# A change to a kernel

A Trainium2 kernel in raw Bass. Each change is traced through the code before it is run; then its result is given, and at the end why.

## The inputs

From the reference program:

~~~python
kernel_name = 'mk_conv_preact_d2_conv_nchw192_cf5e6d'
~~~

The reference program's inputs, by name, type and shape:

~~~text
x: float32 [16, 192, 56, 56]
L0_conv_Wk: float32 [192, 192]
L0_conv_Wv: float32 [192, 192]
L0_conv_Wr: float32 [192, 192]
L0_conv_Wo: float32 [192, 192]
L0_conv_ln_g: float32 [192]
L0_conv_ln_b: float32 [192]
L0_conv_w_decay: float32 [192]
L0_conv_u: float32 [192]
L1_conv_g1: float32 [192]
L1_conv_b1: float32 [192]
L1_conv_g2: float32 [192]
L1_conv_b2: float32 [192]
L1_conv_W_in_x: float32 [384, 192]
L1_conv_W_in_z: float32 [384, 192]
L1_conv_conv_w_f: float32 [384, 4]
L1_conv_conv_b_f: float32 [384]
L1_conv_W_xproj_f: float32 [44, 384]
L1_conv_W_dt_f: float32 [384, 12]
L1_conv_dt_bias_f: float32 [384]
L1_conv_A_log_f: float32 [384, 16]
L1_conv_D_f: float32 [384]
L1_conv_conv_w_b: float32 [384, 4]
L1_conv_conv_b_b: float32 [384]
L1_conv_W_xproj_b: float32 [44, 384]
L1_conv_W_dt_b: float32 [384, 12]
L1_conv_dt_bias_b: float32 [384]
L1_conv_A_log_b: float32 [384, 16]
L1_conv_D_b: float32 [384]
L1_conv_W_out: float32 [192, 384]
L1_conv_b_out: float32 [192]
~~~

## The kernel

This version passes the check below. Parts that the changes do not touch are left out, as marked.

~~~python
from contextlib import ExitStack
import concourse.bass as bass
from concourse import mybir
F32 = mybir.dt.float32
ALU = mybir.AluOpType
ACT = mybir.ActivationFunctionType
B, C, L = 16, 192, 3136
CP, CJ = 96, 2
T, NC = 448, 7
EJ = 3
NS = 16
R = 12
CLAMP = 30.0
NI = 2 * NC
NP = NS // 2
PER = EJ * NP
Q = NI * PER
CHUNK = [(0, c) for c in range(NC)] + [(1, c) for c in reversed(range(NC))]
T1 = T + 1
W2 = 2 * T + 1
ON_VECTOR = [[0, 1, 0, 1, 0, 1, 0, 1]] * 3
NV = [0]
for _q in range(Q):
    NV.append(NV[-1] + ON_VECTOR[_q // NP % EJ][_q % NP])
AHEAD, LAG = 2, 2
NB, NH, NPR = 3, 3, 4
NXC, NDT, NDU, NR2 = 5, 3, 3, 3
DECAY, DUBANK, YBANK, WBANK = (0, 2), 4, 5, (6, 7)
class Waits:
    def __init__(self, e):
        self.e, self.at = e, {}
    def wait_ge(self, sem, value):
        if value > self.at.get(sem.num, 0):
            self.e.wait_ge(sem, value)
            self.at[sem.num] = value
def ch(c):
    return slice(c * T, (c + 1) * T)
def rev(ap, s):
    return ap[:, ::-1] if s else ap
def side_schedule():
    pe, act, dve, pool, sp = [], [], [], [], []
    def conv(i, e, t):
        if (i, e) == (0, 0):
            dve.append((t, "cd", i, e))
        else:
            pe.append((t, "cv", i, e))
        act.extend([(t + 1.9, "c1", i, e), (t + 2.6, "c2", i, e), (t + 3.2, "c3", i, e), (t + 3.9, "c4", i, e)])
        dve.append((t + 4.6, "xc", i, e))
    def step_size(i, e, t):
        pe.append((t, "t", i, e))
        act.extend([(t + 1, "t1", i, e), (t + 2, "t2", i, e), (t + 2.6, "t3", i, e)])
        dve.append((t + 2.9, "td", i, e))
        pool.append((t + 3.9, "du", i, e))
        pe.append((max(NP * (EJ * i + e) - 2, t + 4.5), "dp", i, e))
        o = max(t + 3.4, NP * (EJ * i + e - 2) - 0.5 if i else t)
        sp.extend([(o, "dd", i, e), (o + 0.02, "de", i, e), (t + 5 if i or e else o + 0.01, "ud", i, e)])
    def project(i, t, u, v):
        pe.append((t, "xp", i, 0))
        act.append((t + v, "p1", i, 0))
        sp.append((t + 1.5, "cw", i, 0))
        for e in range(EJ):
            step_size(i, e, t + u[e] if i or not e else (-1.9, 1)[e - 1])
        for G in range(4):
            r = PER * i - NP + 2 * G if i else -100
            if i:
                sp.extend([(max(r + 1, t + 2), "bl", i, G), (max(r + 3, t + 2.1), "cl", i, G)])
            else:
                sp.extend([(t + (5.3 if G else 2) + G, "bl", i, G), (t + 5.9 + G, "cl", i, G)])
    def gate(i, e, t):
        pe.append((t, "z", i, e))
        act.extend([(t + 2, "z1", i, e), (t + 2.7, "z2", i, e), (t + 3.3, "z3", i, e), (t + 4, "z4", i, e)])
        pool.append((t + 4.8, "g", i, e))
# ... lines 73 to 136 left out
    def __init__(self, plan):
        self.plan, self.next = plan, 0
    def due(self, g):
        while self.next < len(self.plan) and self.plan[self.next][0] < g + 1:
            self.next += 1
            yield self.plan[self.next - 1][1:]
def program(nc, d):
    with ExitStack() as ctx:
        build(nc, d, ctx)
def build(nc, d, ctx):
    def sb(name, shape, dt=F32):
        return ctx.enter_context(nc.sbuf_tensor(name, shape, dt))
    def sem(name):
        return ctx.enter_context(nc.semaphore(name))
# ... lines 151 to 184 left out
    ps = ctx.enter_context(nc.psum_tensor("ps", [128, 8, 512], F32))
    s_ld = [sem(f"x_loaded{c}") for c in range(NC)]
    s_last = sem("last_x_stored")
    cd = nc.dram_tensor("bc_rows", (2, 2 * NS, T), F32, kind="Internal").ap()
    nd = nc.dram_tensor("x_normed", (NC, CP, CJ, T), F32, kind="Internal").ap()
    xd = nc.dram_tensor("x_projected", (NC + 1, 128, EJ, T), F32, kind="Internal").ap()
    dd = nc.dram_tensor("taps", (2, 128, EJ, 4, 128), F32, kind="Internal").ap()
    yd = nc.dram_tensor("y_forward", (NC, 128, EJ, T), F32, kind="Internal").ap()
    def x_of(x, b):
        return x[bass.ds(b, 1)].rearrange("o (j p) n -> p (o j) n", p=CP)
# ... lines 195 to 210 left out
    class Norm:
        def __init__(self, ph, banks):
            self.v, self.t, self.a = sem(ph + "_stat_vec"), sem(ph + "_stat_sum"), sem(ph + "_stat_exp")
            self.pm, self.pv = (ps[0:CP, b, 0:CJ] for b in banks)
        def vector(self, e, w, base):
            w.wait_ge(self.t, 1)
            e.tensor_tensor(gs[:, 0, :], mv[:, :, 0], self.pm, ALU.subtract).then_inc(self.v, 1)
            w.wait_ge(self.v, base + 1)
            e.tensor_tensor(gs[:, 1, :], gs[:, 0, :], gs[:, 0, :], ALU.mult).then_inc(self.v, 1)
            w.wait_ge(self.v, base + 2)
            e.tensor_tensor(gs[:, 2, :], mv[:, :, 1], gs[:, 1, :], ALU.add).then_inc(self.v, 1)
            w.wait_ge(self.t, 2)
            e.tensor_scalar(gs[:, 3, :], self.pv, 1e-5, None, ALU.add, ALU.bypass).then_inc(self.v, 1)
            w.wait_ge(self.a, 2)
            e.scalar_tensor_tensor(gs[:, 5, :], self.pm, -1.0, gs[:, 4, :], ALU.mult, ALU.mult).then_inc(self.v, 1)
            return base + 5
        def tensor(self, e, w, base):
            w.wait_ge(self.v, base)
            e.matmul(self.pm, grp[:, :], mv[:, :, 0], start=True, stop=True).then_inc(self.t, 1)
            w.wait_ge(self.v, base + 3)
            e.matmul(self.pv, grp[:, :], gs[:, 2, :], start=True, stop=True).then_inc(self.t, 1)
        def scalar(self, e, w, base):
            w.wait_ge(self.v, base + 4)
            e.activation(gs[:, 3, :], gs[:, 3, :], ACT.Ln).then_inc(self.a, 1)
            w.wait_ge(self.a, 1)
            e.activation(gs[:, 4, :], gs[:, 3, :], ACT.Exp, scale=-0.5).then_inc(self.a, 1)
    b_v0, b_t0, b_a0, b_ws, b_bm, b_bi, b_k = (sem("b_" + k) for k in (
        "stat_vec", "stat_sum", "stat_exp", "scaled", "bias_sum", "bias", "k"))
    KB = 4
    def chunk_of(c):
        return x1[:, :, ch(c)] if c else x0[:, :, :]
    def product(e, b, m, s, t):
        f, r = chunk_of(s), chunk_of(NC - 1 - s)
        o = C * m
        for i in range(CJ):
            last = dict(start=i == 0, stop=i == 1)
            if t == 0:
                k = e.matmul(ps[:, b, 0:T], ws[:, i, o:o + 128], f[:, i, :], **last)
            if t == 1:
                k = e.matmul(ps[:, b, 0:T], ws[:, i, o:o + 128], rev(r[:, i, :], 1), **last)
            if t == 2:
                e.matmul(ps[0:64, b, 0:T], ws[:, i, o + 128:o + C], f[:, i, :], **last)
                k = e.matmul(ps[64:128, b, 0:T], ws[:, i, o + 128:o + C], rev(r[:, i, :], 1), **last)
        return k
    class Before:
        def __init__(self, e, w):
            self.e, self.w = e, w
        def merge(self):
            for j in range(CJ):
                self.e.bn_aggr(mv[:, j, :], st[:, j, :, :].rearrange("p a b -> p (a b)")).then_inc(b_v0, 1)
        def mean(self, b):
            self.w.wait_ge(b_v0, 2)
            return self.e.matmul(ps[0:CP, b, 0:CJ], grp[:, :], mv[:, :, 0], start=True, stop=True)
        def centre(self, b):
            self.e.tensor_tensor(gs[:, 0, :], mv[:, :, 0], ps[0:CP, b, 0:CJ], ALU.subtract).then_inc(b_v0, 1)
        def square(self):
            self.w.wait_ge(b_v0, 3)
            self.e.activation(gs[:, 1, :], gs[:, 0, :], ACT.Square).then_inc(b_a0, 1)
        def variance(self, b):
            self.w.wait_ge(b_a0, 1)
            self.e.matmul(ps[0:CP, b, CJ:2 * CJ], grp[:, :], mv[:, :, 1], start=True, stop=False)
            self.e.matmul(ps[0:CP, b, CJ:2 * CJ], grp[:, :], gs[:, 1, :], start=False, stop=True).then_inc(b_t0, 1)
        def root(self, b):
            e, w = self.e, self.w
            w.wait_ge(b_t0, 1)
            e.activation(gs[:, 3, :], ps[0:CP, b, CJ:2 * CJ], ACT.Ln, bias=eps[0:CP, :]).then_inc(b_a0, 1)
            w.wait_ge(b_a0, 2)
            e.activation(gs[:, 4, :], gs[:, 3, :], ACT.Exp, scale=-0.5).then_inc(b_a0, 1)
        def scaled(self):
            self.w.wait_ge(b_a0, 3)
            for i in range(CJ):
                self.e.activation(ws[:, i, :], w0[:, i, :], ACT.Copy, scale=gs[:, 4, i:i + 1]).then_inc(b_ws, 1)
        def shift(self, b):
            e, w = self.e, self.w
            w.wait_ge(b_a0, 3)
            e.scalar_tensor_tensor(gs[:, 5, :], ps[0:CP, b, 0:CJ], -1.0, gs[:, 4, :], ALU.mult, ALU.mult).then_inc(b_v0, 1)
# ... lines 287 to 301 left out
        def biases(self, b):
            e = self.e
            self.w.wait_ge(b_bm, 1)
            e.activation(bi[:, 0:2], ps[:, b, 2 * CJ:2 * CJ + 2], ACT.Copy).then_inc(b_bi, 1)
            return e.activation(bi[:, 2:4], ps[:, b, 2 * CJ + 2:2 * CJ + 4], ACT.Identity, bias=CLAMP)
        def first_keys(self):
            self.w.wait_ge(b_ws, 2)
            self.w.wait_ge(s_ld[0], 16)
            product(self.e, KB, 0, 0, 0).then_inc(b_k, 1)
    with nc.Block() as blk:
        @blk.sync
        def _(e):
            for dst, src in loads:
                e.dma_start(dst[:], src).then_inc(s_w, 16)
            for c in range(NC):
                e.dma_start(chunk_of(c), x_of(d["x"], 0)[:, :, ch(c)]).then_inc(s_ld[c], 16)
            e.dma_start(x1[:, :, ch(0)], x_of(d["x"], 0)[:, :, ch(0)]).then_inc(s_last, 16)
            e.wait_ge(s_wz, 1)
            e.dma_start(xd[NC][:, :, 0:3], zero[:, :, :]).then_inc(s_wd, 16)
            for k, s in enumerate((1, 0)):
                e.wait_ge(s_wg, k + 1)
                e.dma_start(dd[s], diag[:, :, :, :]).then_inc(s_wd, 16)
                e.wait_ge(s_wd, 16 * (k + 2))
# ... lines 325 to 339 left out
        def _(e):
# ... lines 341 to 343 left out
            e.wait_ge(s_wv, 1)
            e.tensor_tensor(wuv[:, :, 3], wuv[:, :, 2], wuv[:, :, 1], ALU.add).then_inc(s_wv, 1)
            e.wait_ge(s_wv, 2)
            e.tensor_scalar(wuv[:, :, 3], wuv[:, :, 3], 40.0, None, ALU.min, ALU.bypass).then_inc(s_wv, 1)
            e.wait_ge(s_we, 4)
            e.tensor_scalar(wuv[:, :, 3], wuv[:, :, 3], -1.0, None, ALU.add, ALU.bypass)
            e.wait_ge(s_wb, 8)
            e.tensor_copy(outb[:, :], ps[0:CP, 0, 0:CJ])
            e.tensor_copy(bxz[:, 0, :], ps[:, 1, 0:EJ])
            e.tensor_copy(bxz[:, 1, :], ps[:, 2, 0:EJ])
            e.tensor_scalar(bxz[:, 2, :], ps[:, 2, 0:EJ], CLAMP, None, ALU.add, ALU.bypass)
            for j in range(CJ):
                e.tensor_scalar(wo[j][:, :], wo[j][:, :], lnv[:, 0, j:j + 1], -1.0, ALU.mult, ALU.mult)
# ... lines 357 to 360 left out
            for s in range(2):
                e.tensor_scalar(Am[s][:, :, :], Am[s][:, :, :], -1.0, None, ALU.mult, ALU.bypass)
                e.tensor_scalar(vece[s][:, 3, :], vece[s][:, 0, :], CLAMP, None, ALU.add, ALU.bypass)
                for j in range(EJ):
                    e.tensor_scalar(skipd[:, s, j, :], ident[:, :], vece[s][:, 2, j:j + 1], None, ALU.mult, ALU.bypass)
# ... lines 366 to 369 left out
                for j in range(EJ):
                    for k in range(4):
                        m = e.tensor_scalar(diag[:, j, k, :], ident[:, :], tap[:, s, 4 * j + k:4 * j + k + 1], None,
                                            ALU.mult, ALU.bypass)
                m.then_inc(s_wg, 1)
            for c in range(NC):
                e.wait_ge(s_ld[c], 16)
                for j in range(CJ):
                    e.bn_stats(st[:, j, c, :], chunk_of(c)[:, j, :]).then_inc(s_ws, 1)
            e.wait_ge(s_ws, 2 * NC)
            p = Before(e, e)
            p.merge()
            e.wait_ge(s_wm, 1)
            p.centre(3)
            p.shift(3)
        @blk.tensor
        def _(e):
            e.wait_ge(s_w, all_w)
            for o in range(CJ):
                e.matmul(ps[0:CP, 0, o:o + 1], wo[0][:, o * CP:(o + 1) * CP], lnv[:, 1, 0:1], start=True, stop=False)
                e.matmul(ps[0:CP, 0, o:o + 1], wo[1][0:64, o * CP:(o + 1) * CP], lnv[0:64, 1, 1:2], start=False,
                         stop=True).then_inc(s_wb, 1)
            for i, (wt, b) in enumerate(((wx, 1), (wz, 3))):
                for o in range(EJ):
                    for j in range(CJ):
                        m = e.matmul(ps[:, 1 + i, o:o + 1], wt[:, j, o * 128:(o + 1) * 128], vec1[:, b, j:j + 1],
                                     start=j == 0, stop=j == 1)
                    m.then_inc(s_wb, 1)
            p = Before(e, e)
            p.mean(3).then_inc(s_wm, 1)
            p.variance(3)
            p.bias(3)
            p.first_keys()
    at = [0]
    def take(*shape, parts=128, phase=None):
        if phase is not None:
            at[0] += (phase - at[0]) % 4
        n = 1
        for s in shape:
            n *= s
        o = at[0]
        at[0] += n
        assert at[0] <= arena_n, at[0]
        v = arena[0:parts, o:o + n]
        if len(shape) == 2:
            v = v.rearrange("p (a b) -> p a b", a=shape[0])
        elif len(shape) == 3:
            v = v.rearrange("p (a b c) -> p a b c", a=shape[0], b=shape[1])
        return v
    NU = 3 * NC
    MID = NC // 2
    CLOSE = [(MID, MID)] + [(s, c) for s in range(MID + 1, NC) for c in (s, NC - 1 - s)]
    GATES = [(0, MID), (2, MID)]
    for _s in range(MID + 1, NC):
        GATES += [(0, _s), (0, NC - 1 - _s), (2, _s)]
    at[0] = 0
    ys = take(NU, T)
    sw = take(MID + 1, T)
    sg = take(len(GATES), T, phase=2)
    Ot = take(6, T1 + 3, phase=1)[:, :, 0:T1]
    s1 = take(2, T1)
    bq = take(3, 2 * T1)
    kk = take(2, T, phase=0)
    dn = take(3, 2 * T, phase=0)
    rc = take(2, T, phase=2)
    tn = take(2, T, phase=2)
    sq = take(4, T)
    tt = take(8, T, parts=CP, phase=2)
    rd = take(4, T)
    b_ag, b_in = (sem("b_" + k) for k in ("aggr", "init"))
    b_v, b_kv, b_o, b_ed, b_s2, b_s1, b_eb, b_ea = (sem("b_" + k) for k in
                                                         ("v", "kcopy", "max", "edge", "db", "da", "eb", "ea"))
    b_bv, b_sc, b_dn, b_ca, b_ln, b_iv, b_tn, b_nw, b_y = (sem("b_" + k) for k in
                                                           ("bv", "scan", "dennum", "carry", "ln", "inv", "newt",
                                                            "newton", "y"))
    b_r, b_r1, b_r2, b_r3, b_rg = (sem("b_" + k) for k in ("recept", "rrelu", "rexp", "rln", "gate"))
    b_ha, b_h, b_mn, b_hc, b_sq, b_vr, b_rl, b_rs, b_hn, b_op, b_xo = (
        sem("b_" + k) for k in ("hadd", "h", "mean", "cent", "sq", "var", "rln2", "rsq", "hn", "out", "x"))
    b_hx, b_hv = sem("b_hadd_v"), sem("b_h_v")
    b_xb, b_t, b_xa = sem("b_x_biased"), sem("b_out_scaled"), sem("b_x_added")
    s_sw = [sem(f"y_swapped{s}") for s in range(MID + 1)]
    sems0 = [b_v0, b_t0, b_a0, s_last, b_ag, b_in, b_ws, b_bm, b_bi, b_k, b_v, b_kv, b_o, b_ed, b_s2, b_s1, b_eb, b_ea, b_bv,
             b_sc, b_dn, b_ca, b_ln, b_iv, b_tn, b_nw, b_y, b_r, b_r1, b_r2, b_r3, b_rg, b_ha, b_h, b_mn, b_hc, b_sq,
             b_vr, b_rl, b_rs, b_hn, b_op, b_xo, b_hx, b_hv, b_xb, b_t, b_xa, *s_sw, *s_ld]
    VB, JB = 5, (6, 7)
    def atile(u):
        b = 2 * (u % 2)
        return ps[:, b:b + 2, :].rearrange("p a b -> p (a b)")[:, 0:2 * T1]
    def seg(ap):
        return ap.rearrange("p (a b) -> p a b", a=2)[:, :, 1:T1]
    def both(ap):
        return ap.rearrange("p (a b) -> p a b", a=2)
    def late(n):
        s, c = CLOSE[n]
        f = int(c != s)
        return slice(64 * f, 64 * f + 64), f
    LAST = [(n, k) for m in (3, 5) for k in range(2) for n in (m, m + 1)]
    def nth(n, k):
        if n > 2:
            return 6 + LAST.index((n, k))
        return 2 + 2 * k + n - 1 if n else k
    BANKS = {MID: (JB, JB, JB), MID + 1: (JB, JB, (2, 3)), MID + 2: ((KB, VB), JB, JB),
             MID + 3: ((0, 1), (2, 3), (2, 3))}
    def stat(n):
        return ps[:, BANKS[CLOSE[n][0]][0][n % 2], 0:T]
    def half_out(n, k):
        return ps[0:CP, BANKS[CLOSE[n][0]][1 + k][n % 2], 0:T]
    HPOOL = [(MID, 0), (MID, 2), (MID + 1, 0), (MID + 1, 1), (MID + 1, 2), (MID + 2, 0), (MID + 2, 1), (MID + 2, 2),
             (MID + 3, 2)]
    HDVE = [(MID + 3, 0), (MID + 3, 1)]
    def both_ways(s, t):
        c = NC - 1 - s
        n = 0 if s == MID else 2 + 3 * (s - MID - 1)
        if t == 0:
            return ys[:, 3 * s, :], rev(ys[:, 3 * c + 1, :], 1), n, 3 * s + 1 + (s == MID)
        if t == 1:
            return ys[:, 3 * c, :], rev(ys[:, 3 * s + 1, :], 1), n + 1, 3 * s + 2
        return ys[:, 3 * s + 2, :], rev(sw[:, c, :], 1), n + (1 if s == MID else 2), 3 * s + 3
    def gated(w, s):
        w.wait_ge(b_h, HPOOL.index((s, 2)) + 1)
        if s == MID + 3:
            w.wait_ge(b_hv, len(HDVE))
    def plan0():
        pe, act, dve, pool = [], [], [], []
        for m in range(len(GATES)):
            t = 1 + 1.2 * m
            pe.append((t, "r", m, 0))
            act += [(t + 0.7, "r1", m, 0), (t + 1.2, "r2", m, 0)]
        for s, t in HPOOL:
            pool.append((3 * s + 3.6 + (t or s == MID), "h", s, t))
        for s, t in HDVE:
            dve.append((23.6 + 0.01 * t, "h", s, t))
        rounds = {
            MID: dict(mA=14.4, mM=15.2, hc=15.6, sq=15.8, vr=16, rs=16.5, hn=17, o0=17.2, o1=17.9, x0=17.8, x1=18.4),
            MID + 1: dict(mA=18.6, mM=18.7, hc=19.4, sq=19.6, vr=19.7, rs=20.2, hn=20.6, o0=20.8, o1=21.5, x0=23.5, x1=23.77),
            MID + 2: dict(mA=21.2, mM=21.3, hc=22.6, sq=22.8, vr=22.5, rs=23.0, o0=23.3, o1=23.8),
            MID + 3: dict(mA=23.5, mM=23.6, hc=23.81, sq=23.9, vr=24.2, rs=24.3, o0=24.3, o1=24.5)}
        for n, (s, c) in enumerate(CLOSE):
            r = {k: v + 0.001 * n for k, v in rounds[s].items()}
            if n % 2 or not n:
                pe += [(r["mA"], "mA", n, 0), (r["mM"], "mM", n, 0), (r["vr"], "vr", n, 0), (r["o0"], "o", n, 0),
                       (r["o1"], "o", n, 1)]
            dve.append((r["hc"], "hc", n, 0))
            act += [(r["sq"], "sq", n, 0), (r["rs"], "rs", n, 0)]
            if n < 3:
                dve += [(r["hn"], "hn", n, 0), (r["x0"], "xo", n, 0), (r["x1"] + 0.03 * n, "xo", n, 1)]
        for m, (n, k) in enumerate(LAST):
            act.append((23.1 + 0.01 * m, "xb", n, k))
            dve += [((23.7, 24.2, 24.3, 24.4)[m // 2], "t", n, k), ((23.9, 24.25, 24.35, 24.45)[m // 2], "bn", n, k)]
            pool.append((24.1 + 0.1 * m, "xa", n, k))
        return [sorted(p, key=lambda a: a[0]) for p in (pe, act, dve, pool)]
    plan0_pe, plan0_act, plan0_dve, plan0_pool = plan0()
    ROUNDS = 3 * NC + 12
    def layer0_vector(e):
        w = Waits(e)
        for k in range(3):
            e.memset(Ot[:, 2 * k, 0:1], -1e38).then_inc(b_in, 1)
            e.memset(bq[:, k, 0:T1 + 1:T1], 0.0).then_inc(b_in, 1)
        for k in range(2):
            e.memset(s1[:, k, 0:1], -1e38).then_inc(b_in, 1)
        steps = Steps(plan0_dve)
        def side(g):
            for name, n, k in steps.due(g):
                if name == "h":
                    i = HDVE.index((n, k))
                    a, b, m, units = both_ways(n, k)
                    w.wait_ge(b_y, units)
                    w.wait_ge(b_rg, m + 1)
                    e.tensor_tensor(a, a, b, ALU.add).then_inc(b_hx, 1)
                    w.wait_ge(b_hx, i + 1)
                    e.tensor_tensor(a, a, sg[:, m, :], ALU.mult).then_inc(b_hv, 1)
                    continue
                s, c = CLOSE[n]
                late_rows, f = late(n)
                o = stat(n)
                ha, hm = ys[:, 3 * c, :], ys[late_rows, 3 * s + 2, :]
                if name == "hc":
                    w.wait_ge(b_mn, n + 1)
                    e.tensor_tensor(ha, ha, o, ALU.subtract).then_inc(b_hc, 1)
                    e.tensor_tensor(hm, hm, rev(o[late_rows, :], f), ALU.subtract).then_inc(b_hc, 1)
                if name == "hn":
                    w.wait_ge(b_rs, n + 1)
                    e.tensor_tensor(ha, ha, o, ALU.mult).then_inc(b_hn, 1)
                    e.tensor_tensor(hm, hm, rev(o[late_rows, :], f), ALU.mult).then_inc(b_hn, 1)
                if name == "xo":
                    x = x1[:, k, ch(c)]
                    w.wait_ge(b_op, nth(n, k) + 1)
                    e.scalar_tensor_tensor(x, half_out(n, k), outb[:, k:k + 1], x, ALU.add, ALU.add).then_inc(b_xo, 1)
                    w.wait_ge(b_xo, nth(n, k) + 1)
                    e.bn_stats(st[:, k, c, :], x).then_inc(b_ag, 1)
                if name == "t":
                    w.wait_ge(b_op, nth(n, k) + 1)
                    w.wait_ge(b_rs, n + 1)
                    e.tensor_tensor(tt[:, LAST.index((n, k)), :], half_out(n, k), rd[0:CP, n - 3, :], ALU.mult).then_inc(b_t, 1)
                if name == "bn":
                    w.wait_ge(b_xa, LAST.index((n, k)) + 1)
                    e.bn_stats(st[:, k, c, :], x1[:, k, ch(c)]).then_inc(b_ag, 1)
        for U in range(ROUNDS):
            if U < NU:
                s, t = divmod(U, 3)
                w.wait_ge(b_kv, U + 1)
                w.wait_ge(b_o, U - 2)
                w.wait_ge(b_s1, U - 5)
                w.wait_ge(b_ed, U - 5)
                h = t // 2
                e.tensor_tensor_scan(Ot[:, 2 * t + s % 2, 1:T1], wuv[:, h, 2:3].to_broadcast([128, T]),
                                     kk[:, U % 2, :], Ot[:, 2 * t + 1 - s % 2, T:T1] if s else -1e38, ALU.add,
                                     ALU.max).then_inc(b_o, 1)
            u = U - 2
            if 0 <= u < NU:
                w.wait_ge(b_sc, u + 1)
                w.wait_ge(b_ca, min(u, NU - 4) + 1)
                w.wait_ge(b_y, u - 2)
                e.scalar_tensor_tensor(both(dn[:, u % 3, :]), seg(bq[:, u % 3, :]), wuv[:, u % 3 // 2, 3:4],
                                       seg(atile(u)), ALU.mult, ALU.add).then_inc(b_dn, 1)
            side(U - 0.5)
            u = U - 1
            if 0 <= u < NU:
                w.wait_ge(b_eb, u + 1)
                w.wait_ge(b_v, u + 1)
                w.wait_ge(b_bi, 1)
                e.scalar_tensor_tensor(bq[:, u % 3, T1 + 1:2 * T1], ps[:, VB, 0:T], bi[:, u % 3 // 2:u % 3 // 2 + 1],
                                       bq[:, u % 3, 1:T1], ALU.add, ALU.mult).then_inc(b_bv, 1)
            u = U - 3
            if 0 <= u < NU:
                t = tn[:, u % 2, :]
                w.wait_ge(b_tn, u + 1)
                e.scalar_tensor_tensor(t, t, 2.0, rc[:, u % 2, :], ALU.subtract, ALU.mult).then_inc(b_nw, 1)
            u = U - 1
            if 0 <= u < NU:
                w.wait_ge(b_ea, u + 1)
                w.wait_ge(b_bv, u + 1)
                w.wait_ge(b_ca, u - 2)
                w.wait_ge(b_in, 8)
                e.tensor_tensor_scan(atile(u), atile(u), bq[:, u % 3, :], 0.0, ALU.mult, ALU.add).then_inc(b_sc, 1)
            side(U)
        w.wait_ge(b_ag, 2 * NC)
        for j in range(CJ):
            e.bn_aggr(mv[:, j, :], st[:, j, :, :].rearrange("p a b -> p (a b)"))
    def busy(e, n, b):
        for _ in range(n):
            e.matmul(ps[:, b, 0:3 * 128], ident[:, :], skipd[:, 0, :, :].rearrange("p a b -> p (a b)"), start=True, stop=True)
    def layer0_tensor(e):
        w = Waits(e)
        def keys(u):
            w.wait_ge(b_kv, u)
            product(e, KB, 0, *divmod(u, 3)).then_inc(b_k, 1)
        steps = Steps(plan0_pe)
        def side(g):
            for name, n, k in steps.due(g):
                if name == "r":
                    t, s = GATES[n]
                    w.wait_ge(b_bi, 1)
                    w.wait_ge(b_rg, n - 1)
                    product(e, JB[n % 2], 2, s, t).then_inc(b_r, 1)
                    continue
                two = (n, n + 1) if n else (n,)
                s = CLOSE[n][0]
                if name == "mA":
                    w.wait_ge(b_rg, len(GATES))
                    if s < MID + 3:
                        w.wait_ge(b_h, HPOOL.index((s, 1 if s > MID else 0)) + 1)
                    if s == MID + 1:
                        w.wait_ge(b_xo, nth(0, 1) + 1)
                    if s == MID + 2:
                        w.wait_ge(b_kv, NU)
                        w.wait_ge(b_bv, NU)
                    if s == MID + 3:
                        w.wait_ge(b_hv, len(HDVE))
                        w.wait_ge(b_dn, NU)
                    for m in two:
                        e.matmul(stat(m), ones[:, :], ys[:, 3 * CLOSE[m][1], :], start=True, stop=False)
                if name == "mM":
                    gated(w, s)
                    for m in two:
                        rows, f = late(m)
                        e.matmul(stat(m), ones[rows, :], rev(ys[rows, 3 * s + 2, :], f), start=False,
                                 stop=True).then_inc(b_mn, 1)
                if name == "vr":
                    for m in two:
                        w.wait_ge(b_sq, 2 * m + 1)
                        e.matmul(stat(m), ones[:, :], sq[:, 2 * (m % 2), :], start=True, stop=False)
                    for m in two:
                        rows, f = late(m)
                        w.wait_ge(b_sq, 2 * m + 2)
                        e.matmul(stat(m), ones[rows, :], rev(sq[rows, 2 * (m % 2) + 1, :], f), start=False,
                                 stop=True).then_inc(b_vr, 1)
                if name == "o":
                    for m in two:
                        if s < MID + 2:
                            w.wait_ge(b_hn, 2 * m + 2)
                        else:
                            w.wait_ge(b_hc, 2 * m + 2)
                        if s == MID and k:
                            w.wait_ge(b_xo, nth(0, 0) + 1)
                        if s == MID + 1 and k:
                            w.wait_ge(b_dn, NU - 1)
                        if s == MID + 2 and not k:
                            w.wait_ge(b_xo, nth(m - 2, 0) + 1)
                        if s == MID + 3 and not k:
                            w.wait_ge(b_xo, nth(m - 4, 1) + 1)
                        if s >= MID + 2 and k:
                            w.wait_ge(b_t, LAST.index((m, 0)) + 1)
                        e.matmul(half_out(m, k), wo[0][:, k * CP:(k + 1) * CP], ys[:, 3 * CLOSE[m][1], :],
                                 start=True, stop=False)
                    for m in two:
                        rows, f = late(m)
                        e.matmul(half_out(m, k), wo[1][rows, k * CP:(k + 1) * CP], rev(ys[rows, 3 * s + 2, :], f),
                                 start=False, stop=True).then_inc(b_op, 1)
        for U in range(ROUNDS):
            if U + 1 < NU:
                keys(U + 1)
            side(U - 0.5)
            if U < NU:
                w.wait_ge(b_bv, U)
                product(e, VB, 1, *divmod(U, 3)).then_inc(b_v, 1)
            side(U)
        w.wait_ge(b_rs, 5)
        busy(e, 6, KB)
    def layer0_scalar(e):
        w = Waits(e)
        def copy(u):
            w.wait_ge(b_k, u + 1)
            w.wait_ge(b_s2, u - 1)
            e.activation(kk[:, u % 2, :], ps[:, KB, 0:T], ACT.Copy).then_inc(b_kv, 1)
        steps = Steps(plan0_act)
        def side(g):
            for name, n, k in steps.due(g):
                o = ps[:, JB[n % 2], 0:T] if name in ("r1", "r2") else stat(n)
                if name == "r1":
                    w.wait_ge(b_r, n + 1)
                    e.activation(o, o, ACT.Relu, bias=bi[:, 2 + GATES[n][0] // 2:3 + GATES[n][0] // 2]).then_inc(b_r1, 1)
                    w.wait_ge(b_r1, n + 1)
                    e.activation(o, o, ACT.Exp, scale=-1.0, bias=CLAMP).then_inc(b_r2, 1)
                if name == "r2":
                    w.wait_ge(b_r2, n + 1)
                    e.activation(o, o, ACT.Ln, bias=1.0).then_inc(b_r3, 1)
                    w.wait_ge(b_r3, n + 1)
                    e.activation(sg[:, n, :], o, ACT.Exp, scale=-1.0, bias=half[:, :]).then_inc(b_rg, 1)
                if name in ("sq", "rs"):
                    s, c = CLOSE[n]
                    rows, f = late(n)
                if name == "sq":
                    w.wait_ge(b_hc, 2 * n + 2)
                    w.wait_ge(b_vr, n - 1)
                    e.activation(sq[:, 2 * (n % 2), :], ys[:, 3 * c, :], ACT.Square).then_inc(b_sq, 1)
                    e.activation(sq[rows, 2 * (n % 2) + 1, :], ys[rows, 3 * s + 2, :], ACT.Square).then_inc(b_sq, 1)
                if name == "xb":
                    c = CLOSE[n][1]
                    w.wait_ge(b_v, NU)
                    w.wait_ge(s_last, 16)
                    e.activation(x1[:, k, ch(c)], chunk_of(c)[:, k, :], ACT.Identity, bias=outb[:, k:k + 1]).then_inc(b_xb, 1)
                if name == "rs":
                    w.wait_ge(b_vr, n + 1)
                    e.activation(o, o, ACT.Ln, bias=eps[:, :]).then_inc(b_rl, 1)
                    w.wait_ge(b_rl, n + 1)
                    e.activation(rd[:, n - 3, :] if n > 2 else o, o, ACT.Exp, scale=-0.5).then_inc(b_rs, 1)
        copy(0)
        for U in range(ROUNDS):
            if U + 1 < NU:
                copy(U + 1)
            u = U - 2
            if 0 <= u < NU:
                w.wait_ge(b_dn, u + 1)
                w.wait_ge(b_nw, u - 1)
                e.activation(rc[:, u % 2, :], dn[:, u % 3, 0:T], ACT.Ln).then_inc(b_ln, 1)
                w.wait_ge(b_ln, u + 1)
                e.activation(rc[:, u % 2, :], rc[:, u % 2, :], ACT.Exp, scale=-1.0).then_inc(b_iv, 1)
            side(U - 0.5)
            if U < NU:
                s, t = divmod(U, 3)
                if U + 3 < NU:
                    w.wait_ge(b_o, U + 1)
                    w.wait_ge(b_s1, U - 2)
                    e.activation(Ot[:, 2 * t + 1 - s % 2, 0:1], Ot[:, 2 * t + s % 2, T:T1], ACT.Copy).then_inc(b_ed, 1)
                w.wait_ge(b_s2, U + 1)
                b = bq[:, t, 1:T1]
                e.activation(b, b, ACT.Exp).then_inc(b_eb, 1)
                w.wait_ge(b_s1, U + 1)
                w.wait_ge(b_dn, U - 1)
                e.activation(both(atile(U)), s1[:, U % 2, :].unsqueeze(1).to_broadcast([128, 2, T1]), ACT.Exp,
                             bias=wuv[:, t // 2, 2:3]).then_inc(b_ea, 1)
            u = U - 1
            if 0 <= u < NU - 3:
                w.wait_ge(b_sc, u + 1)
                e.activation(bq[:, u % 3, 0:T1 + 1:T1], atile(u)[:, T:2 * T1:T1], ACT.Copy).then_inc(b_ca, 1)
            side(U)
    def layer0_pool(e):
        w = Waits(e)
        steps = Steps(plan0_pool)
        def side(g):
            for name, s, k in steps.due(g):
                if name == "xa":
                    m = LAST.index((s, k))
                    x = x1[:, k, ch(CLOSE[s][1])]
                    w.wait_ge(b_t, m + 1)
                    w.wait_ge(b_xb, m + 1)
                    e.tensor_tensor(x, tt[:, m, :], x, ALU.add).then_inc(b_xa, 1)
                    continue
                i = HPOOL.index((s, k))
                a, b, m, units = both_ways(s, k)
                w.wait_ge(b_y, units)
                w.wait_ge(b_rg, m + 1)
                if k == 2:
                    w.wait_ge(s_sw[NC - 1 - s], 32)
                e.tensor_tensor(a, a, b, ALU.add).then_inc(b_ha, 1)
                w.wait_ge(b_ha, i + 1)
                e.tensor_tensor(a, a, sg[:, m, :], ALU.mult).then_inc(b_h, 1)
        for U in range(ROUNDS):
            if U < NU:
                s, t = divmod(U, 3)
                w.wait_ge(b_o, U + 1)
                w.wait_ge(b_kv, U + 1)
                w.wait_ge(b_dn, U - 2)
                e.tensor_tensor(bq[:, t, 1:T1], kk[:, U % 2, :], Ot[:, 2 * t + s % 2, 1:T1],
                                ALU.subtract).then_inc(b_s2, 1)
                w.wait_ge(b_ed, U - 2)
                w.wait_ge(b_in, 8)
                w.wait_ge(b_ea, U - 1)
                e.tensor_tensor(s1[:, U % 2, 1:T1], Ot[:, 2 * t + s % 2, 0:T], Ot[:, 2 * t + s % 2, 1:T1],
                                ALU.subtract).then_inc(b_s1, 1)
            u = U - 2
            if 0 <= u < NU:
                w.wait_ge(b_iv, u + 1)
                w.wait_ge(b_y, u - 1)
                e.tensor_tensor(tn[:, u % 2, :], dn[:, u % 3, 0:T], rc[:, u % 2, :], ALU.mult).then_inc(b_tn, 1)
            u = U - 3
            if 0 <= u < NU:
                w.wait_ge(b_nw, u + 1)
                e.tensor_tensor(ys[:, u, :], dn[:, u % 3, T:2 * T], tn[:, u % 2, :], ALU.mult).then_inc(b_y, 1)
            side(U)
    def layer0_sync(e):
        for s in range(MID + 1):
            e.wait_ge(b_y, 3 * s + 3)
            for f in range(2):
                e.dma_start(sw[64 - 64 * f:128 - 64 * f, s, :],
                            ys[64 * f:64 * f + 64, 3 * s + 2, :]).then_inc(s_sw[s], 16)
    at[0] = 0
    nrm = take(2, CJ * T, parts=CP)
    xh = [take(EJ, T + 3) for _ in range(2)]
    xc = take(NXC, T, phase=0)
    dt = take(NDT, T, phase=2)
    du = take(NDU, T, phase=0)
    dt2 = take(NR2, 2, T)
    du2 = take(NR2, T, phase=0)
    res = take(T)
    br = take(NP, T, phase=2)
    cr = take(NP, T, phase=2)
    bb = take(NB, 2 * T1)
    hh = take(NH, 2 * T1 + 2, phase=0)[:, :, 0:2 * T1]
    pr = take(NPR, 2 * T)
    yf = take(EJ, T)
    gy = take(EJ, T)
    gz = take(EJ, T, phase=2)
    zs = take(T, phase=0)
    car = take(2 * EJ, NP)
    tmp = gz[0:CP, :, :]
    plans, jobs, first = side_schedule()
    plan_pe, plan_act, plan_dve, plan_pool, plan_sp = plans
    n1 = Norm("c", (5, 6))
    c_ex, c_rs, c_bv, c_bp, c_sc, c_ca, c_mc, c_sm, c_ya, c_yv = (
        sem("c_" + k) for k in ("decay", "reset", "bprod_v", "bprod_p", "scan", "carry", "mulc", "sum", "yfwd", "ybwd"))
    c_wt, c_cd, c_st = sem("c_job"), sem("c_conv_v"), sem("c_stat")
    c_wf = [sem(f"c_free{b}") for b in range(8)]
    c_ns, c_nc, c_nq, c_nr, c_nm = (sem("c_" + k) for k in ("nsc", "ncen", "nsq", "nrs", "nrm"))
    c_pad, c_xh, c_c1, c_c2, c_c3, c_c4 = (sem("c_" + k) for k in ("pad", "halo", "crel", "cexp", "cln", "csig"))
    c_t1, c_t2, c_t3, c_du, c_dp = (sem("c_" + k) for k in ("tabs", "texp", "tln", "du", "dups"))
    c_z1, c_z2, c_z3, c_z4, c_g = (sem("c_" + k) for k in ("zrel", "zexp", "zln", "zsig", "gate"))
    s_nw, s_xw, s_yw, s_cw, s_dg, s_out = (sem(k) for k in ("n_stored", "xp_stored", "y_stored", "bc_stored",
                                                            "taps_loaded", "x_stored"))
    s_xl, s_nl, s_yl = ([sem(f"{k}{b}") for b in range(2)] for k in ("xp_loaded", "n_loaded", "y_loaded"))
    s_dt, s_du = ([sem(f"{k}{b}") for b in range(n)] for k, n in (("dt_spread", 2 * NR2), ("du_spread", NR2)))
    s_bl, s_cl = ([sem(f"{k}{G}") for G in range(4)] for k in ("b_loaded", "c_loaded"))
    sems1 = [n1.v, n1.t, n1.a, c_ex, c_rs, c_bv, c_bp, c_sc, c_ca, c_mc, c_sm, c_ya, c_yv, c_wt, c_cd, c_st, *c_wf, c_ns, c_nc,
             c_nq, c_nr, c_nm, c_pad, c_xh, c_c1, c_c2, c_c3, c_c4, c_t1, c_t2, c_t3, c_du,
             c_dp, c_z1, c_z2, c_z3, c_z4, c_g, s_nw, s_xw, s_yw, s_cw, s_dg, s_out, *s_xl, *s_nl, *s_yl, *s_dt, *s_du, *s_bl, *s_cl]
    def filled(w, name, i, e=0):
        if (name, i, e) == ("cv", 0, 0):
            w.wait_ge(c_cd, 4)
            return
        w.wait_ge(c_wt, jobs[name, i, e][0] + 1)
    def bank_of(name, i, e=0):
        return jobs[name, i, e][1]
    def freed(w, name, i, e=0):
        _, b, k = jobs[name, i, e]
        w.wait_ge(c_wf[b], k + 1)
    def pair(q):
        r, p = divmod(q, NP)
        i, e = divmod(r, EJ)
        return r, i, e, p, CHUNK[i][0]
    def two(ap):
        return ap.rearrange("p (a b) -> p a b", a=2)[:, :, 0:T]
    def decays(q):
        b = DECAY[q % 2]
        return ps[:, b:b + 2, :].rearrange("p a b -> p (a b)")[:, 0:2 * T1]
    def b_loaded(w, i, p):
        w.wait_ge(s_bl[p // 2], 32 * (i + 1))
    def spread(w, sems, k, r):
        if r >= 0:
            w.wait_ge(sems[k], 32 * (r // NR2 + 1))
    def product_done(w, q):
        if ON_VECTOR[q // NP % EJ][q % NP]:
            w.wait_ge(c_bv, NV[q + 1])
        else:
            w.wait_ge(c_bp, q + 1 - NV[q + 1])
    def y_free(w, r):
        w.wait_ge(c_ya, min(r, EJ * NC))
        w.wait_ge(c_yv, r - EJ * NC)
    def layer1_tensor(e):
        w = Waits(e)
        n1.tensor(e, w, 0)
        before = Before(e, w)
        busy(e, 2, DUBANK)
        steps = Steps(plan_pe)
        behind = {("n1", 0): (2, DUBANK), ("n2", 0): (3, DUBANK), ("cv", 2): (3, YBANK), ("xp", 0): (1, YBANK)}
        def job(name, i, k):
            _, b, n = jobs[name, i, k]
            w.wait_ge(c_wf[b], n)
            return ps[:, b, 0:T]
        def side(g):
            for name, i, k in steps.due(g):
                s, c = CHUNK[i]
                if name == "dp":
                    r = EJ * i + k
                    freed(w, "cv", 0, 0)
                    w.wait_ge(c_du, r + 1)
                    w.wait_ge(c_bv, NV[NP * r])
                    e.matmul(ps[:, DUBANK, 0:T], rep[64:128, :], du[64:128, r % NDU, :], start=True,
                             stop=True).then_inc(c_dp, 1)
                    continue
                if name == "n1":
                    w.wait_ge(c_ns, 2 * i + 2)
                    o = job(name, i, k)
                    for j in range(CJ):
                        m = e.matmul(o[0:CP, :], ones[0:CP, 0:CP], nrm[:, i % 2, j * T:j * T + T], start=j == 0, stop=j == 1)
                    m.then_inc(c_wt, 1)
                if name == "n2":
                    w.wait_ge(c_nq, 2 * i + 2)
                    o = job(name, i, k)
                    for j in range(CJ):
                        m = e.matmul(o[0:CP, :], ones[0:CP, 0:CP], tmp[:, j, :], start=j == 0, stop=j == 1)
                    m.then_inc(c_wt, 1)
                if name == "x":
                    w.wait_ge(c_nm, 2 * i + 2)
                    o = job(name, i, k)
                    for j in range(CJ):
                        m = e.matmul(o, wx[:, j, k * 128:(k + 1) * 128], nrm[:, i % 2, j * T:j * T + T], start=j == 0,
                                     stop=j == 1)
                    m.then_inc(c_wt, 1)
                if name == "cv":
                    if s:
                        w.wait_ge(s_xl[i % 2], 32 * ((i - NC) // 2 + 1))
                        w.wait_ge(s_dg, 16)
                    else:
                        freed(w, "x", i, k)
                        w.wait_ge(c_xh, i)
                        w.wait_ge(c_pad, 1)
                    o = job(name, i, k)
                    for q in range(4):
                        h = 3 - q if s else q
                        m = e.matmul(o, diag[:, k, q, :], xh[i % 2][:, k, h:h + T], start=q == 0, stop=q == 3)
                    m.then_inc(c_wt, 1)
                if name == "xp":
                    o = job(name, i, k)
                    for j in range(EJ):
                        r = EJ * i + j
                        freed(w, "cv", i, j)
                        m = e.matmul(o[0:64, :], xpw[s][:, j, :], xc[:, r % NXC, :], start=j == 0, stop=j == EJ - 1)
                    m.then_inc(c_wt, 1)
                if name == "t":
                    freed(w, "xp", i)
                    o = job(name, i, k)
                    e.matmul(o, wdt[s][:, k * 128:(k + 1) * 128], res[0:R + 1, :], start=True, stop=True).then_inc(c_wt, 1)
                if name == "z":
                    w.wait_ge(s_nl[i % 2], 16 * ((i - NC) // 2 + 1))
                    o = job(name, i, k)
                    for j in range(CJ):
                        m = e.matmul(o, wz[:, j, k * 128:(k + 1) * 128], nrm[:, i % 2, j * T:j * T + T], start=j == 0,
                                     stop=j == 1)
                    m.then_inc(c_wt, 1)
                if name == "gm":
                    job(name, i, k)
                    before.mean(bank_of("gm", 0)).then_inc(c_wt, 1)
# ... lines 953 to 997 left out
    def layer1_vector(e):
        w = Waits(e)
        w.wait_ge(n1.v, n1.vector(e, w, 0))
        e.tensor_scalar(nrm[:, 0, T:2 * T], x1[:, 1, ch(0)], gs[:, 4, 1:2], gs[:, 5, 1:2], ALU.mult,
                        ALU.add).then_inc(c_ns, 1)
        e.memset(xh[0][:, :, 0:3], 0.0).then_inc(c_pad, 1)
        for b in DECAY:
            e.memset(ps[:, b, T:T1], 0.0)
        steps = Steps(plan_dve)
        before = Before(e, w)
        def side(g):
            for name, i, k in steps.due(g):
# ... lines 1010 to 1043 left out
                if name == "cd":
                    freed(w, "x", i, k)
                    o = ps[:, DUBANK, 0:T]
                    for q in range(4):
# ... lines 1048 to 1051 left out
                        else:
                            e.scalar_tensor_tensor(o, h, g, o, ALU.mult, ALU.add).then_inc(c_cd, 1)
                if name == "xc":
                    w.wait_ge(c_c4, r + 1)
                    b = bank_of("cv", i, k)
                    o = xc[:, r % NXC, :]
                    e.scalar_tensor_tensor(o, ps[:, b, 0:T], vece[s][:, 0, k:k + 1], o, ALU.add,
                                           ALU.mult).then_inc(c_wf[b], 1)
                if name == "td":
                    w.wait_ge(c_t3, r + 1)
                    b = bank_of("t", i, k)
                    o = dt[:, r % NDT, :]
                    e.scalar_tensor_tensor(o, ps[:, b, 0:T], 0.0, o, ALU.max, ALU.add).then_inc(c_wf[b], 1)
                if name == "ye":
                    n = EJ * (i - NC) + k
# ... lines 1067 to 1071 left out
                if name == "ou":
                    filled(w, "o", i, k)
                    b = bank_of("o", i, k)
                    x = x1[:, k, ch(c)]
                    e.scalar_tensor_tensor(x, ps[0:CP, b, 0:T], bout[:, k:k + 1], x, ALU.add,
                                           ALU.add).then_inc(c_wf[b], 1)
        def product(q):
            r, i, k, p, s = pair(q)
            w.wait_ge(c_dp, r + 1)
            b_loaded(w, i, p)
            w.wait_ge(c_sc, q - NB + 1)
            e.tensor_tensor(two(bb[:, q % NB, :]), ps[:, DUBANK, 0:T].unsqueeze(1).to_broadcast([128, 2, T]),
                            br[:, p - 1:p + 1, :], ALU.mult).then_inc(c_bv, 1)
        def scan(q):
            r, i, k, p, s = pair(q)
            w.wait_ge(c_ex, 2 * q + 2)
            product_done(w, q)
            w.wait_ge(c_rs, q + 1)
            w.wait_ge(c_mc, q - NH + 1)
            w.wait_ge(c_ca, q - NH + 1)
            n = p - p % 2 + s
            e.tensor_tensor_scan(rev(hh[:, q % NH, 0:W2], s), rev(decays(q)[:, 0:W2], s), rev(bb[:, q % NB, 0:W2], s),
                                 car[:, 2 * k + p % 2, n:n + 1] if i % NC else 0.0, ALU.mult, ALU.add).then_inc(c_sc, 1)
        side(-10)
        for g in range(-AHEAD, Q):
# ... lines 1097 to 1102 left out
    def layer1_scalar(e):
# ... lines 1104 to 1106 left out
        before = Before(e, w)
# ... lines 1108 to 1226 left out
        def decay(q):
            r, i, k, p, s = pair(q)
            spread(w, s_dt, 2 * (r % NR2) + p % 2, r)
            if q < 2:
                for b in range(4):
                    w.wait_ge(c_wf[b], first.get(b, 0))
            w.wait_ge(c_sc, q - 1)
            for a in range(2):
                n = p - p % 2 + a
                e.activation(two(decays(q))[:, a, :], dt2[:, r % NR2, p % 2, :], ACT.Exp,
                             scale=Am[s][:, 2 * k + p % 2, n:n + 1]).then_inc(c_ex, 1)
        def reset(q):
            r, i, k, p, s = pair(q)
            n = p - p % 2 + 1 - s
            w.wait_ge(c_sc, q - NB + 1)
            if i % NC:
                w.wait_ge(c_ca, q - PER + 1)
            e.activation(bb[:, q % NB, T:T1], car[:, 2 * k + p % 2, n:n + 1] if i % NC else zero[:, 0, 0:1],
                         ACT.Copy).then_inc(c_rs, 1)
        def carry(q):
            r, i, k, p, s = pair(q)
            w.wait_ge(c_sc, q + 1)
            h = hh[:, q % NH, :]
            n = p - p % 2
            e.activation(car[:, 2 * k + p % 2, n:n + 2], h[:, 0:T1 + 1:T1] if s else h[:, T - 1:W2:T1],
                         ACT.Copy).then_inc(c_ca, 1)
        side(-10)
# ... lines 1254 to 1266 left out
        def side(g):
            for name, i, k in steps.due(g):
                r = EJ * i + k
                if name == "nm":
                    w.wait_ge(c_nr, i + 1)
                    freed(w, "n1", i)
                    for j in range(CJ):
                        o = nrm[:, i % 2, j * T:j * T + T]
                        e.tensor_tensor(o, o, tmp[:, 2, :], ALU.mult).then_inc(c_nm, 1)
                if name == "du":
                    freed(w, "t", i, k)
                    freed(w, "cv", i, k)
                    w.wait_ge(c_dp, r - NDU + 1)
                    spread(w, s_du, (r - NDU) % NR2, r - NDU)
                    e.tensor_tensor(du[:, r % NDU, :], dt[:, r % NDT, :], xc[:, r % NXC, :],
                                    ALU.mult).then_inc(c_du, 1)
                if name == "g":
                    freed(w, "z", i, k)
                    e.tensor_tensor(gz[:, k, :], gz[:, k, :], zs[:, :], ALU.mult).then_inc(c_g, 1)
        def product(q):
            r, i, k, p, s = pair(q)
            spread(w, s_du, r % NR2, r)
            b_loaded(w, i, p)
            w.wait_ge(c_sc, q - NB + 1)
            e.tensor_tensor(two(bb[:, q % NB, :]), du2[:, r % NR2, :].unsqueeze(1).to_broadcast([128, 2, T]),
                            br[:, p:p + 2, :], ALU.mult).then_inc(c_bp, 1)
        def output(q):
            r, i, k, p, s = pair(q)
            w.wait_ge(c_sc, q + 1)
            w.wait_ge(s_cl[p // 2], 32 * (i + 1))
            w.wait_ge(c_sm, q - NPR + 1)
            e.tensor_tensor(pr[:, q % NPR, :].rearrange("p (a b) -> p a b", a=2), two(hh[:, q % NH, :]),
                            cr[:, p - p % 2:p - p % 2 + 2, :], ALU.mult).then_inc(c_mc, 1)
# ... lines 1300 to 1398 left out
            def _(e):
                for q in sems1:
                    e.sem_clear(range(q.num, q.num + 1))
                layer0_pool(e)
# ... lines 1403 to 1408 left out
            def _(e):
                layer1_sync(e, xnext, xout)
# ... lines 1411 to 1416 left out
        def _(e):
            for k in (s_last, *s_ld):
                e.wait_ge(k, 16)
def kernel(**inputs):
# ... lines 1421 to 1425 left out
    def wt(a, p):
        t = a.T
        return np.ascontiguousarray(t.reshape(t.shape[0] // p, p, t.shape[1]).transpose(1, 0, 2))
    def cols(names, p):
        return np.ascontiguousarray(np.stack([v[n].reshape(-1, p).T for n in names], axis=1))
    def tiles(names):
        return np.ascontiguousarray(np.stack(
            [np.stack([v[n][0:128], np.concatenate([v[n][128:]] * 2)], axis=1) for n in names], axis=1))
    arrays = {
        "x": np.concatenate([v["x"].reshape(B, C, L), np.zeros((1, C, L), v["x"].dtype)]),
        "c_ident": np.eye(128, dtype=np.float32),
        "c_rep": np.tile(np.eye(64, dtype=np.float32), (2, 2)),
# ... lines 1438 to 1462 left out
    d = {k: nc.dram_tensor("in_" + k, a.shape, mybir.dt.from_np(a.dtype), kind="ExternalInput").ap()
         for k, a in arrays.items()}
    d["out"] = nc.dram_tensor("out_0", (B, C, L), F32, kind="ExternalOutput").ap()
# ... lines 1466 to 1469 left out
~~~

## The check

Each version is built for the chip and then run in the instruction-level simulator with its race detector on. The run must end, and the outputs must be finite and agree with the reference within bounds. A version can fail by a data race, a semaphore race, a deadlock, NaN or inf, wrong values, a read of memory that it has not written, or a refusal by the build. The simulator fills memory that was never written with NaN and refuses most reads of bytes that still belong to an earlier tile.

## Change 1, to the kernel above

~~~diff
--- before.py
+++ after.py
@@ -567,13 +567,13 @@
         for U in range(ROUNDS):
             if U < NU:
                 s, t = divmod(U, 3)
-                w.wait_ge(b_kv, U + 1)
+                w.wait_ge(b_k, U + 1)
                 w.wait_ge(b_o, U - 2)
                 w.wait_ge(b_s1, U - 5)
                 w.wait_ge(b_ed, U - 5)
                 h = t // 2
                 e.tensor_tensor_scan(Ot[:, 2 * t + s % 2, 1:T1], wuv[:, h, 2:3].to_broadcast([128, T]),
-                                     kk[:, U % 2, :], Ot[:, 2 * t + 1 - s % 2, T:T1] if s else -1e38, ALU.add,
+                                     ps[:, KB, 0:T], Ot[:, 2 * t + 1 - s % 2, T:T1] if s else -1e38, ALU.add,
                                      ALU.max).then_inc(b_o, 1)
             u = U - 2
             if 0 <= u < NU:
@@ -613,6 +613,7 @@
         w = Waits(e)
         def keys(u):
             w.wait_ge(b_kv, u)
+            w.wait_ge(b_o, u)
             product(e, KB, 0, *divmod(u, 3)).then_inc(b_k, 1)
         steps = Steps(plan0_pe)
         def side(g):
@@ -726,8 +727,6 @@
                     e.activation(rd[:, n - 3, :] if n > 2 else o, o, ACT.Exp, scale=-0.5).then_inc(b_rs, 1)
         copy(0)
         for U in range(ROUNDS):
-            if U + 1 < NU:
-                copy(U + 1)
             u = U - 2
             if 0 <= u < NU:
                 w.wait_ge(b_dn, u + 1)
@@ -749,6 +748,8 @@
                 w.wait_ge(b_dn, U - 1)
                 e.activation(both(atile(U)), s1[:, U % 2, :].unsqueeze(1).to_broadcast([128, 2, T1]), ACT.Exp,
                              bias=wuv[:, t // 2, 2:3]).then_inc(b_ea, 1)
+            if U + 1 < NU:
+                copy(U + 1)
             u = U - 1
             if 0 <= u < NU - 3:
                 w.wait_ge(b_sc, u + 1)
~~~

### Trace

1. The diff, hunk by hunk.
 - `layer0_vector`: the max scan waits on `b_k` instead of `b_kv`, and its second input becomes `ps[:, KB, 0:T]` (bank 4) instead of `kk[:, U % 2, :]`.
 - `keys(u)` in `layer0_tensor`: adds `w.wait_ge(b_o, u)` before the matmul into bank 4.
 - `layer0_scalar`: `copy(U + 1)`, which reads bank 4 and writes `kk`, leaves the top of the trip.
 - `layer0_scalar`: it returns after the `atile` Exp and before the carry copy.

2. Is the new operand legal? The scan takes `wuv` (SBUF, broadcast) and `ps[:, KB, 0:T]` (PSUM), both 128 by 448 fp32, and writes `Ot` in SBUF. It has one PSUM tensor input, 1792 bytes in one 2 KiB bank. The operand fits.

3. Are bank 4's bytes written before the read? `first_keys` raises `b_k` to 1; `keys(u)` raises it to u+1. Scan 0 waits for 1, scan 10 for 11, scan 20 for 21, so each sees its own product.

4. Can PE overwrite bank 4 too early? `keys(1)` waits `b_kv` 1 and `b_o` 1, so both copy 0 and scan 0 are finished. `keys(20)` waits 20 and 20. After the loop, `mA` for MID+2 reuses KB behind `b_kv` 21 and `b_bv` 21. `b_bv` 21 needs `b_eb` 21, which needs `b_s2` 21, and Pool's subtraction needs `b_o` 21. The last scan is therefore covered.

5. Is `kk` still protected? Pool reads slot U%2 after `w.wait_ge(b_kv, U + 1)`. `copy(u)` waits `b_s2` u-1: copy 2 needs subtraction 0 done before reusing slot 0, and copy 20 needs subtraction 18. The Vector scan no longer reads `kk`, so dropping its `b_kv` wait leaves no `kk` read uncovered.

6. Does moving the copy close a cycle? At trip 0 ACT has kv=1. PE's `keys(1)` needs `b_o` 1, which scan 0 gives from `b_k` 1. Pool gives s2=1 and s1=1; ACT runs both Exps, and then copy 1 finds `b_k` 2. At trip 10, PE's `keys(11)` needs copy 10, now at the end of ACT trip 9, and scan 10, first in Vector trip 10. Copy 10 itself needs `b_k` 11 from PE trip 9, plus the earlier ACT waits `b_s2` 10, `b_s1` 10 and `b_dn` 8. Vector's `b_dn` 8 comes at trip 9 and needs `b_ca` 8, issued in ACT trip 8. All edges point to earlier positions. At trip 19 copy 20 is the last.

7. Do the side jobs alter that? For `r` of n, `b_rg` n-1 comes from `r2` of n-2, 1.2 trips earlier. `mA` at 14.4 needs `r2` of gate 10 at 14.2, in the side call before ACT's moved copy. `o` at 17.2 needs `hn` at 17 in the same half slot on Vector, which is behind scan 17 only. No loop appears.

8. Who else touches bank 4 while the scan reads it? `copy(u)` on ACT does: `w.wait_ge(b_k, u + 1)`, then `e.activation(kk[:, u % 2, :], ps[:, KB, 0:T], ACT.Copy)`. Scan u on Vector also waits `b_k` u+1. What orders the two? The scan's other waits are `b_o` u-2, `b_s1` u-5 and `b_ed` u-5; the copy's other wait is `b_s2` u-1. None is raised by the partner at index u. For u=0, scan 0 and copy 0 both start from `b_k` 1 alone. For u=10 the copy needs `b_s2` 9 and the scan `b_o` 8. In the old code the scan read `kk` in SBUF and bank 4 had a single reader.

9. Do two reads count? The Trainium skill's PSUM page states that ScalarE and VectorE accessing one bank and quadrant together raise a `PSUM_COLLISION`, reads against reads included, with wrong data for the readers. Both streams cover all four quadrants of bank 4 for 448 columns. By contrast, the unchanged `b_dn` instruction, which reads `atile(u)` on Vector, waits `b_ca`, raised by ACT's read of the same banks; that pair stays apart.

10. Are the remaining places clean? `b_k` gains one more waiter with the same single chain of increments, and PE's `b_o` wait reads a counter that only Vector raises. No semaphore fault shows. `layer1_pool` and the block order around it are partly left out; the finding does not rest on them.

11. Weighing: data flow, overwrites and progress hold. The one fault is scan u and copy u reading PSUM bank 4 from two engines with no order between them, first at u=0. The expected result is a bank conflict report; the remaining doubt is whether the detector counts two reads.

Verdict before the run: it fails with a data race (chance of passing: 32 in 100).

### Result

The version failed with a data race.

~~~text
PsumBankConflict: PSUM bank conflict (core 0): DVE READ(ps) and the earlier Activation READ(ps) both use PSUM bank 4, partitions 0-31, and nothing orders them: the earlier instruction is Activation instruction #12 and engine DVE is only synchronized with Activation instructions through #11.
Prior Instruction I-678 : ACT Activation wait:S[b_k]>=1 out=[dt.float32@arena_set+22440:[[36800, 128], [1, 448]]] in=[dt.float32@ps_set+2048:[[4096, 128], [1, 448]], 0, 1, 0] func=ActivationFunctionType.Copy  update:S[b_kcopy]++1
Current Instruction I-1136 : DVE TensorScalarPtr wait:S[b_k]>=1 out=[dt.float32@arena_set+16134:[[36800, 128], [1, 448]]] in=[dt.float32@wuv_set+2:[[8, 128], [0, 448]], -100000000000000000000000000000000000000, dt.float32@ps_set+2048:[[4096, 128], [1, 448]]] op0=AluOpType.add reverse0=False op1=AluOpType.max reverse1=False apply_transpose=False is_tensor_scalar_addr=False is_scalar_tensor_tensor=True is_tensor_tensor_scan=True negate_second_output=False  update:S[b_max]++1
  F
~~~

## Trying a fix

Step 8 found this: the message's ACT read with b_k >= 1 is copy 0, its DVE read with b_k >= 1 is scan 0, both on bank 4. The repair must order each pair; a `b_o` wait in `copy(u)` keeps the scan reading PSUM directly.

~~~diff
--- before.py
+++ after.py
@@ -693,4 +693,5 @@
             w.wait_ge(b_k, u + 1)
             w.wait_ge(b_s2, u - 1)
+            w.wait_ge(b_o, u + 1)
             e.activation(kk[:, u % 2, :], ps[:, KB, 0:T], ACT.Copy).then_inc(b_kv, 1)
         steps = Steps(plan0_act)
~~~

Count u + 1 of `b_o` is raised by scan u, so copy u starts after it; `keys(u + 1)` already follows both. The new risk is a cycle: copy U + 1 ends up behind all of Vector trip U. That trip needs `b_eb`, `b_ea`, `b_iv` and `b_ca` only from ACT trip U - 1, and `hn` of job 0 comes after scan 17, so none shows. Left-out layer 1 lines leave a small doubt. Chance of passing: 88 in 100.

The patched version passed the check.

The run confirms that the `b_o` wait in `copy(u)` closes the fault and that no cycle arises with the copy still late in the trip; it was not run on a chip. The patch cures the fault: it keeps the direct PSUM read and gives up the overlap of copy u with scan u and with the rest of Vector trip u - 1 before it. One slip in the forecast: "only from ACT trip U - 1" fails for the second scan's `w.wait_ge(b_ca, u - 2)`, whose count comes from ACT trip U - 3. `Waits` never emits that wait, since the `b_dn` instruction earlier in the same trip has already waited for at least that count, so the finding stands.

## Why change 1 failed

The rule is on the Trainium skill's PSUM page: two engines on one bank and quadrant must be ordered, two reads included. Before the change, the scan read `kk` in SBUF behind `b_kv`, so it followed the copy and stayed off the bank. A chip would be harmed if the reads overlap, which nothing prevents: the page reports status 1004 and wrong data for colliding reads.

The trace in hindsight. Step 8 decided it, with step 9 supplying the rule. The doubt in step 11, whether two reads count, is settled: they do.
Three side claims are false.
Step 4: "After the loop, `mA` for MID+2". It is planned at 21.2 and issued in trip 21 of 33.
Step 7: "behind scan 17 only". In Vector trip 17 the `b_dn` instruction for u = 15 also precedes that side call.
Step 8: "bank 4 had a single reader". True for the keys; later `stat(4)` is bank 4 too, read by `hc` on Vector and `rs` on ScalarE.
The no-deadlock finding of steps 6 and 7 is borne out by the patched version, which keeps the late copy, adds one more wait to it and runs to the end. No decisive step rested on left-out lines.

To carry over. When a consumer is switched from an SBUF copy to the PSUM bank that another engine is copying out, check for an order between the two readers themselves; a shared wait on the matmul orders neither against the other.
